# A change to a kernel

A Trainium2 kernel in Tile for eight cores. Each change is traced through the code before it is run; then its result is given, and at the end why.

## The reference

~~~python
import numpy as np
import jax
import jax.numpy as jnp
def _softmax(x, axis=-1):
    return jax.nn.softmax(x, axis=axis)
def _gelu(x):
    return jax.nn.gelu(x, approximate=True)
def _silu(x):
    return jax.nn.silu(x)
def _sigmoid(x):
    return jax.nn.sigmoid(x)
def _layernorm(x, axis=-1, eps=1e-05):
    m = jnp.mean(x, axis=axis, keepdims=True)
    v = jnp.var(x, axis=axis, keepdims=True)
    return (x - m) / jnp.sqrt(v + eps)
def _scatter_add(tgt, idx, src, axis=0):
    return tgt.at[idx].add(src)
def _segment_sum(src, seg, n):
    return jax.ops.segment_sum(src, seg, n)
kernel_name = 'mk_sandwich_d1_jaxref_r8_9dc564'
def setup_float32(seed: int=0):
    np.random.seed(seed)
    _w = jnp.asarray
    def _L0_attn_setup():
        import jax, jax.numpy as jnp
        import numpy as np
        D_MODEL = 128
        NHEAD = 16
        D_K = D_MODEL // NHEAD
        MAX_REL = 128
        key = jax.random.key(0)
        ks = jax.random.split(key, 6)
        B, S = (4, 256)
        s = 1.0 / np.sqrt(D_MODEL)
        x = jax.random.normal(ks[0], (B, S, D_MODEL), dtype=jnp.float32)
        W_qkv = jax.random.normal(ks[1], (D_MODEL, 3 * D_MODEL), dtype=jnp.float32) * s
        b_qkv = jnp.zeros((3 * D_MODEL,), dtype=jnp.float32)
        W_out = jax.random.normal(ks[2], (D_MODEL, D_MODEL), dtype=jnp.float32) * s
        b_out = jnp.zeros((D_MODEL,), dtype=jnp.float32)
        rel_bias = jax.random.normal(ks[3], (2 * MAX_REL + 1, NHEAD), dtype=jnp.float32) * 0.02
        return {'x': x, 'W_qkv': W_qkv, 'b_qkv': b_qkv, 'W_out': W_out, 'b_out': b_out, 'rel_bias': rel_bias}
    _L0_attn_in = _L0_attn_setup()
    def _L0_ffn_setup():
        import jax, jax.numpy as jnp
        import numpy as np
        D_IN, D_HID = (128, 512)
        def _ternary(key, shape):
            return jax.random.randint(key, shape, -1, 2).astype(jnp.float32)
        def _tlin(x, w, s):
            return jnp.einsum('bsi,oi->bso', x, w) * s
        key = jax.random.key(0)
        ks = jax.random.split(key, 12)
        inv = lambda fan: 1.0 / np.sqrt(fan).astype(np.float32)
        return {'x': jax.random.normal(ks[0], (4, 256, D_IN), dtype=jnp.float32), 'w1_w': _ternary(ks[1], (D_HID, D_IN)), 'w1_s': jax.random.uniform(ks[2], (D_HID,), dtype=jnp.float32) * inv(D_IN), 'w2_w': _ternary(ks[3], (D_HID, D_IN)), 'w2_s': jax.random.uniform(ks[4], (D_HID,), dtype=jnp.float32) * inv(D_IN), 'h1_w': _ternary(ks[5], (D_HID, D_HID)), 'h1_s': jax.random.uniform(ks[6], (D_HID,), dtype=jnp.float32) * inv(D_HID), 'h2_w': _ternary(ks[7], (D_HID, D_HID)), 'h2_s': jax.random.uniform(ks[8], (D_HID,), dtype=jnp.float32) * inv(D_HID), 'w3_w': _ternary(ks[9], (D_IN, D_HID)), 'w3_s': jax.random.uniform(ks[10], (D_IN,), dtype=jnp.float32) * inv(D_HID)}
    _L0_ffn_in = _L0_ffn_setup()
    _d = {'L0_attn_x': _L0_attn_in['x'], 'L0_attn_W_qkv': _L0_attn_in['W_qkv'], 'L0_attn_b_qkv': _L0_attn_in['b_qkv'], 'L0_attn_W_out': _L0_attn_in['W_out'], 'L0_attn_b_out': _L0_attn_in['b_out'], 'L0_attn_rel_bias': _L0_attn_in['rel_bias'], 'L0_ffn_w1_w': _L0_ffn_in['w1_w'], 'L0_ffn_w1_s': _L0_ffn_in['w1_s'], 'L0_ffn_w2_w': _L0_ffn_in['w2_w'], 'L0_ffn_w2_s': _L0_ffn_in['w2_s'], 'L0_ffn_h1_w': _L0_ffn_in['h1_w'], 'L0_ffn_h1_s': _L0_ffn_in['h1_s'], 'L0_ffn_h2_w': _L0_ffn_in['h2_w'], 'L0_ffn_h2_s': _L0_ffn_in['h2_s'], 'L0_ffn_w3_w': _L0_ffn_in['w3_w'], 'L0_ffn_w3_s': _L0_ffn_in['w3_s']}
    _x0 = _d['L0_attn_x']
    _d['L0_attn_x'] = jax.random.normal(jax.random.fold_in(jax.random.key(0), 1), (8, 256, 128), dtype=_x0.dtype)
    del _x0
    return _d
def reference_float32(L0_attn_x, L0_attn_W_qkv, L0_attn_b_qkv, L0_attn_W_out, L0_attn_b_out, L0_attn_rel_bias, L0_ffn_w1_w, L0_ffn_w1_s, L0_ffn_w2_w, L0_ffn_w2_s, L0_ffn_h1_w, L0_ffn_h1_s, L0_ffn_h2_w, L0_ffn_h2_s, L0_ffn_w3_w, L0_ffn_w3_s):
    def _L0_attn_ref(x, W_qkv, b_qkv, W_out, b_out, rel_bias):
        import jax, jax.numpy as jnp
        import numpy as np
        D_MODEL = 128
        NHEAD = 16
        D_K = D_MODEL // NHEAD
        MAX_REL = 128
        B, S, D = x.shape
        qkv = x @ W_qkv + b_qkv
        qkv = qkv.reshape(B, S, 3, NHEAD, D_K)
        q, k, v = (qkv[:, :, 0], qkv[:, :, 1], qkv[:, :, 2])
        scores = jnp.einsum('bihd,bjhd->bhij', q, k) / jnp.sqrt(jnp.float32(D_K))
        idxs = jnp.arange(S)
        rel = jnp.clip(idxs[:, None] - idxs[None, :] + MAX_REL, 0, 2 * MAX_REL)
        bias = rel_bias[rel]
        scores = scores + jnp.transpose(bias, (2, 0, 1))[None]
        attn = jax.nn.softmax(scores, axis=-1)
        out = jnp.einsum('bhij,bjhd->bihd', attn, v).reshape(B, S, D)
        return out @ W_out + b_out
    def _L0_ffn_ref(x, w1_w, w1_s, w2_w, w2_s, h1_w, h1_s, h2_w, h2_s, w3_w, w3_s):
        import jax, jax.numpy as jnp
        import numpy as np
        D_IN, D_HID = (128, 512)
        def _ternary(key, shape):
            return jax.random.randint(key, shape, -1, 2).astype(jnp.float32)
        def _tlin(x, w, s):
            return jnp.einsum('bsi,oi->bso', x, w) * s
        h = jax.nn.silu(_tlin(x, w1_w, w1_s)) * _tlin(x, w2_w, w2_s)
        h = jax.nn.gelu(_tlin(h, h1_w, h1_s), approximate=False)
        h = jax.nn.gelu(_tlin(h, h2_w, h2_s), approximate=False)
        return _tlin(h, w3_w, w3_s)
    x = L0_attn_x
    x = x + _layernorm(_L0_attn_ref(_layernorm(x, axis=-1), L0_attn_W_qkv, L0_attn_b_qkv, L0_attn_W_out, L0_attn_b_out, L0_attn_rel_bias), axis=-1)
    x = x + _layernorm(_L0_ffn_ref(_layernorm(x, axis=-1), L0_ffn_w1_w, L0_ffn_w1_s, L0_ffn_w2_w, L0_ffn_w2_s, L0_ffn_h1_w, L0_ffn_h1_s, L0_ffn_h2_w, L0_ffn_h2_s, L0_ffn_w3_w, L0_ffn_w3_s), axis=-1)
    return x
_drawn_inputs = setup_float32
def setup_float32(seed=0):
    import zlib
    import numpy as np
    out = dict(_drawn_inputs(seed))
    spreads = {'L0_attn_b_qkv': (0.0, 0.1), 'L0_attn_b_out': (0.0, 0.1)}
    factors = {'L0_attn_rel_bias': 7.081}
    for name, (base, spread) in spreads.items():
        noise = np.random.default_rng([zlib.crc32(name.encode()), seed]).standard_normal(out[name].shape)
        drawn = base * np.exp(spread * noise) if base else spread * noise
        out[name] = jnp.asarray(drawn.astype(out[name].dtype))
    for name, factor in factors.items():
        out[name] = (out[name] * factor).astype(out[name].dtype)
    return out
def setup_inputs():
    return {k: jnp.asarray(v).astype(jnp.bfloat16) for k, v in setup_float32(0).items()}
def reference(**inputs):
    out = reference_float32(**{k: v.astype(jnp.float32) for k, v in inputs.items()})
    return jax.tree.map(lambda v: v.astype(jnp.bfloat16), out)
~~~

## The kernel

This version passes the check below.

~~~python
import math
from contextlib import ExitStack
from concourse import mybir
import concourse.bass as bass
ACT = mybir.ActivationFunctionType
ALU = mybir.AluOpType
AX = mybir.AxisListType
BF = mybir.dt.bfloat16
F32 = mybir.dt.float32
def input_shard_spec():
    return {"L0_attn_x": (("core_a", "core_b", "hbm"), None, None)}
def kernel(tc, ins, outs):
    nc = tc.nc
    out = outs[0]
    x = ins["L0_attn_x"][0]
    P = 128
    EPS = 1e-5
    with ExitStack() as es:
        cp = es.enter_context(tc.sbuf_pool(name="const", bufs=1))
        wk = es.enter_context(tc.sbuf_pool(name="work", bufs=2))
        pp = es.enter_context(tc.sbuf_pool(name="probs", bufs=8))
        ps_o = es.enter_context(tc.psum_pool(name="ps_o", bufs=1))
        ps_m = es.enter_context(tc.psum_pool(name="ps_m", bufs=2))
        ps_w = es.enter_context(tc.psum_pool(name="ps_w", bufs=1))
        es_s = ExitStack()
        ps_s = es_s.enter_context(tc.psum_pool(name="ps_s", bufs=2))
        dp = es.enter_context(tc.tile_pool(name="dram", bufs=1, space=bass.MemoryType.DRAM))
        def masked(t):
            return t.rearrange("p (a w) -> p a w", w=136)[:, :, 0:P].rearrange("p a (g q) -> p a g q", q=32)[:, :, :, 0:8]
        def loads():
            nc.sync.dma_start(out=x_sb[:], in_=x.rearrange("(h p) d -> p h d", p=P))
            rb = ins["L0_attn_rel_bias"]
            nc.scalar.dma_start(out=rb4[:], in_=bass.AP(tensor=rb[0:P, :].tensor, offset=0, ap=[[16, P], [43 * 16, 4], [1, 16]]))
            nc.sync.dma_start(out=wqkv[:], in_=ins["L0_attn_W_qkv"][:, :])
            nc.sync.dma_start(out=bqr[0:1, :], in_=ins["L0_attn_b_qkv"].rearrange("(o d) -> o d", o=1))
            for nm in ("w2_s", "w1_s"):
                nc.sync.dma_start(out=scl[nm][:], in_=ins["L0_ffn_" + nm].rearrange("(p c) -> p c", c=4))
            nc.sync.dma_start(out=w1n[:], in_=ins["L0_ffn_w1_w"].rearrange("(p c) i -> p c i", c=4))
            nc.sync.dma_start(out=w2n[:], in_=ins["L0_ffn_w2_w"].rearrange("(p c) i -> p c i", c=4))
            nc.sync.dma_start(out=wo[:], in_=ins["L0_attn_W_out"][:, :])
        def loads2():
            G.dma_start(out=bo[0:1, :], in_=ins["L0_attn_b_out"].rearrange("(o d) -> o d", o=1))
            with nc.allow_non_contiguous_dma(reason="scale column"):
                G.dma_start(out=s3[:], in_=ins["L0_ffn_w3_s"].rearrange("(p o) -> p o", o=1))
            for nm in ("h1_s", "h2_s"):
                G.dma_start(out=scl[nm][:], in_=ins["L0_ffn_" + nm].rearrange("(p c) -> p c", c=4))
        def ct(shape, dt, nm):
            return cp.tile(shape, dt, name=nm)
        ones = ct([P, 2 * P], BF, "ones")
        ident = ct([P, P], BF, "ident")
        e127 = ct([P, P], BF, "e127")
        sel0 = ct([P, P], BF, "sel0")
        mhalf = ct([P, 2], F32, "mhalf")
        dz = ct([P, 512], BF, "dz")
        warm = ct([P, 2], F32, "warm")
        x_sb = ct([P, 2, P], BF, "x_sb")
        rbc = ct([P, 4, 16], BF, "rbc")
        rb4 = ct([P, 4, 16], BF, "rb4")
        wqkv = ct([P, 3 * P], BF, "wqkv")
        bqr = ct([P, 3 * P], BF, "bqr")
        bqm = ct([P, 544], BF, "bqm")
        w1n = ct([P, 4, P], BF, "w1n")
        w2n = ct([P, 4, P], BF, "w2n")
        h1n = ct([P, 4, 512], BF, "h1n")
        h2n = ct([P, 4, 512], BF, "h2n")
        w3n = ct([P, 512], BF, "w3n")
        wo = ct([P, P], BF, "wo")
        bo = ct([P, P], BF, "bo")
        s3 = ct([P, 1], BF, "s3")
        scl = {nm: ct([P, 4], BF, "sc_" + nm) for nm in ("w1_s", "w2_s", "h1_s", "h2_s")}
        sf = {nm: ct([P, 4], F32, "sf_" + nm) for nm in ("w1_s", "w2_s", "h1_s", "h2_s")}
        ext_sb = ct([16, 512], BF, "ext_sb")
        ext_d = dp.tile([16, 512], BF, name="ext_d")
        raw_d = dp.tile([16, 512], BF, name="raw_d")
        tb = [ct([P, 8, 258], BF, f"tb{g}") for g in range(2)]
        st = ct([P, 2, 6], F32, "st")
        mv = ct([P, 2, 2], F32, "mv")
        ve0 = ct([P, 2], F32, "ve0")
        wqm = ct([P, 544], BF, "wqm")
        xc = ct([P, 2, P], F32, "xc")
        hn = ct([P, 2, P], BF, "hn")
        hTj = ct([P, 2, 2, 64], BF, "hTj")
        qm = [ct([P, 4, P], BF, f"qm{h}") for h in range(2)]
        kT = ct([P, 2, P], BF, "kT")
        vext = ct([P, 2, 16, 9], BF, "vext")
        w1T = ct([P, 4, P], BF, "w1T")
        w2T = ct([P, 4, P], BF, "w2T")
        h1T = ct([P, 4, 4, P], BF, "h1T")
        h2T = ct([P, 4, 4, P], BF, "h2T")
        w3T = ct([P, 4, P], BF, "w3T")
        dgs = {nm: ct([P, 4, P], BF, "dg_" + nm) for nm in ("w1_s", "w2_s")}
        dg3 = ct([P, P], BF, "dg3")
        icent = ct([P, P], BF, "icent")
        woc = ct([P, P], BF, "woc")
        boc = ct([P, P], BF, "boc")
        mo = ct([P, 2], F32, "mo")
        mo2 = ct([P, 2], F32, "mo2")
        hTjf = hTj[:].rearrange("p j r s -> p j (r s)")
        V, S, T, G = nc.vector, nc.scalar, nc.tensor, nc.gpsimd
        cur = {"wk": wk}
        def pow_rs(ve, n, tagn):
            rs = cur["wk"].tile([P, n], F32, name="rs", tag="rs" + tagn)
            G.tensor_tensor(out=rs[:], in0=ve, in1=mhalf[:, 0:n], op=ALU.pow)
            return rs
        def diag(eng, nm, c):
            eng.tensor_scalar(out=dgs[nm][:, c, :], in0=ident[:], scalar1=sf[nm][:, c:c + 1], scalar2=None, op0=ALU.mult)
        def keep_warm(tile_, n, w=512):
            for c in range(0, n * w, P):
                T.matmul(tile_[:, c % w:c % w + P], ones[:, 0:P], dz[:, 0:P], start=True, stop=True)
        def small_w(wn, nm, pst):
            for c in range(4):
                T.matmul(pst[:, c, :], wn[:, c, :], dgs[nm][:, c, :], start=True, stop=True)
        def big_w(wn, c2, pool, tag):
            pst = pool.tile([P, 2, 4, P], BF, name="wt_ps", tag=tag)
            for c in range(2):
                for e in range(4):
                    T.transpose(pst[:, c, e, :], wn[:, 2 * c2 + c, :].rearrange("p (q e) -> p e q", e=4)[:, e, :], ident[:])
            return pst
        def big_ev(eng, pst, wT, c2):
            dst = wT[:, 2 * c2:2 * c2 + 2, :, :]
            eng.copy(out=dst, in_=pst[:]) if eng is S else eng.tensor_copy(out=dst, in_=pst[:])
        def attn_scores(half, gp, J):
            s_ps = s0_ps if (half, gp, J) == (0, 0, 0) else ps_s.tile([P, 2, 4, P], F32, name="s_ps", tag="s")
            for g2 in range(2):
                g = 2 * gp + g2
                rows = slice(32 * g, 32 * g + 32)
                T.matmul(s_ps[:, g2, :, :].rearrange("p a i -> p (a i)"), kT[rows, J, :], qm[half][rows, :, :].rearrange("p a i -> p (a i)"), start=True, stop=True)
            return s_ps
        def attn_exp(s_ps):
            pe_ = pp.tile([P, 8, P], BF, name="pexp", tag="pexp")
            S.activation(pe_[:], s_ps[:].rearrange("p g a i -> p (g a) i"), ACT.Exp, scale=1.0 / math.sqrt(8.0))
            return pe_
        def attn_mul(half, gp, J, pe_, parts=1):
            pm = pp.tile([P, 8, P], BF, name="pmul", tag="pmul")
            u0 = P * half - 2 * J + 2
            w = 8 // parts
            for k in range(parts):
                V.tensor_tensor(out=pm[:, k * w:k * w + w, :], in0=pe_[:, k * w:k * w + w, :], in1=tb[gp][:, k * w:k * w + w, u0:u0 + P], op=ALU.mult)
            return pm
        def attn_av(half, gp, pms):
            for hh in range(8):
                h = 8 * gp + hh
                for J in range(2):
                    T.matmul(o_all[:, half, h, :], pms[J][:, hh, :], vext[:, J, h, :], start=(J == 0), stop=(J == 1))
        chk = ct([P, 128], BF, "chk")
        cjunk = ct([1, 128], F32, "cjunk")
        n_f = ct([1, 1], F32, "n_f")
        n_i = ct([1, 1], mybir.dt.int32, "n_i")
        def in_range(src, n, lo, hi, dst):
            ge = wk.tile([P, n], F32, name="ge", tag=f"ge{n}")
            le = wk.tile([P, n], F32, name="le", tag=f"le{n}")
            G.tensor_scalar(out=ge[:], in0=src, scalar1=lo, scalar2=None, op0=ALU.is_ge)
            G.tensor_scalar(out=le[:], in0=src, scalar1=hi, scalar2=None, op0=ALU.is_le)
            G.tensor_tensor(out=dst, in0=ge[:], in1=le[:], op=ALU.mult)
        rdens = ct([P, 32], F32, "rdens")
        def check():
            V.scalar_tensor_tensor(out=chk[:, 0:32], in0=rdens[:], scalar=1e-30, in1=rdens[:], op0=ALU.max, op1=ALU.is_equal)
            V.scalar_tensor_tensor(out=chk[:, 32:64], in0=rdens[:], scalar=1e20, in1=rdens[:], op0=ALU.min, op1=ALU.is_equal)
        def check_ext():
            in_range(rb4[:].rearrange("p k h -> p (k h)"), 64, -20.0, 20.0, chk[:, 64:128])
        def check_all():
            n_ps = ps_o.tile([P, 128], F32, name="n_ps", tag="o")
            T.matmul(n_ps[0:1, :], ones[:, 0:1], chk[:], start=True, stop=True)
            S.activation(cjunk[:], n_ps[0:1, :], ACT.Copy, accum_out=n_f[:])
            S.copy(out=n_i[:], in_=n_f[:])
        class Tail:
            def __init__(self, half):
                self.half = half
                self.split = 1 + half
            def ps(self, shape, dt, nm):
                pool, tag = self.pool
                return pool.tile(shape, dt, name=nm, tag=tag)
            def sm(self, n, nm):
                return cur["wk"].tile([P, n], F32, name=nm)
            def onorm(self):
                o_ps = o_all[:, self.half, :, :]
                rden = rdens[:, 16 * self.half:16 * self.half + 16]
                V.reciprocal(out=rden, in_=o_ps[:, :, 8])
                on = cur["wk"].tile([P, 16, 8], BF, name="on")
                V.tensor_tensor(out=on[:], in0=o_ps[:, :, 0:8], in1=rden.unsqueeze(2).to_broadcast([P, 16, 8]), op=ALU.mult)
                self.otr(on[:])
            def otr(self, on):
                self.ot_ps = self.ps([P, P], BF, "ot_ps")
                T.transpose(self.ot_ps[:], on.rearrange("p h d -> p (h d)"), ident[:])
            def yproj(self, eng=V):
                oT = cur["wk"].tile([P, P], BF, name="oT")
                if eng is S:
                    S.copy(out=oT[:], in_=self.ot_ps[:])
                else:
                    V.tensor_copy(out=oT[:], in_=self.ot_ps[:])
                self.y_ps = self.ps([P, P], F32, "y_ps")
                T.matmul(self.y_ps[:], ones[:, 0:P], boc[:], start=True, stop=False)
                T.matmul(self.y_ps[:], oT[:], woc[:], start=False, stop=True)
            def bn(self):
                self.st1 = self.sm(6, "st1")
                V.bn_stats(out=self.st1[:], in_=self.y_ps[:])
            def aggr(self):
                self.mv1 = self.sm(2, "mv1")
                V.bn_aggr(out=self.mv1[:], in_=self.st1[:])
            def rs1(self):
                ve1 = self.sm(1, "ve1")
                V.tensor_scalar(out=ve1[:], in0=self.mv1[:, 1:2], scalar1=EPS, scalar2=None, op0=ALU.add)
                self.r1 = pow_rs(ve1[:], 1, "1")
            def cov(self):
                xy = cur["wk"].tile([P, P], F32, name="xy")
                self.cov2 = self.sm(1, "cov2")
                V.scalar_tensor_tensor(out=xy[:], in0=self.y_ps[:], scalar=2.0 / P, in1=xc[:, self.half, :], op0=ALU.mult, op1=ALU.mult, accum_out=self.cov2[:])
            def rs2a(self):
                self.t1 = self.sm(1, "t1")
                V.scalar_tensor_tensor(out=self.t1[:], in0=self.r1[:], scalar=self.mv1[:, 1:2], in1=self.cov2[:], op0=ALU.mult, op1=ALU.add)
            def rs2b(self):
                ve2 = self.sm(1, "ve2")
                V.scalar_tensor_tensor(out=ve2[:], in0=self.t1[:], scalar=self.r1[:], in1=ve0[:, self.half:self.half + 1], op0=ALU.mult, op1=ALU.add)
                self.r2 = pow_rs(ve2[:], 1, "2")
            def res1(self):
                self.x1c = cur["wk"].tile([P, P], F32, name="x1c")
                V.scalar_tensor_tensor(out=self.x1c[:], in0=self.y_ps[:], scalar=self.r1[:], in1=xc[:, self.half, :], op0=ALU.mult, op1=ALU.add)
            def h2n(self, eng=V):
                h2 = cur["wk"].tile([P, P], BF, name="h2")
                if eng is S:
                    S.activation(h2[:], self.x1c[:], ACT.Identity, scale=self.r2[:])
                else:
                    V.tensor_scalar(out=h2[:], in0=self.x1c[:], scalar1=self.r2[:], scalar2=None, op0=ALU.mult)
                self.h2_ps = self.ps([P, P], BF, "h2_ps")
                T.transpose(self.h2_ps[:], h2[:], ident[:])
            def h2c(self, eng=V):
                self.h2t = cur["wk"].tile([P, P], BF, name="h2t")
                if eng is S:
                    S.copy(out=self.h2t[:], in_=self.h2_ps[:])
                else:
                    V.tensor_copy(out=self.h2t[:], in_=self.h2_ps[:])
            def x1f(self, dst=None):
                self.x1 = dst or cur["wk"].tile([P, P], F32, name="x1")
                G.tensor_scalar(out=self.x1[:], in0=self.x1c[:], scalar1=mv[:, self.half, 0:1], scalar2=None, op0=ALU.add)
            def z(self, k):
                if k == 0:
                    self.zs = []
                    self.gg = cur["wk"].tile([P, 4, P], BF, name="gg")
                    self.z2 = cur["wk"].tile([P, 4, P], BF, name="z2")
                    self.f0 = cur["wk"].tile([P, 4, P], BF, name="f0")
                    self.th = cur["wk"].tile([P, 4, P], F32, name="th")
                    self.f = [self.f0[:, c, :] for c in range(4)]
                    self.nf = []
                w = (w1T, w2T)[k]
                n = self.split if k == 0 else 1
                for b in range(n):
                    z = self.ps([P, 4 // n, P], F32, "z")
                    for c in range(4 // n):
                        T.matmul(z[:, c, :], w[:, b * (4 // n) + c, :], self.h2t[:], start=True, stop=True)
                    self.zs.append(z)
            def zpart(self, k):
                return self.zs[k][:] if self.split == 2 else self.zs[0][:, 2 * k:2 * k + 2, :]
            def tanh(self):
                if self.split == 2:
                    for k in range(2):
                        S.activation(self.th[:, 2 * k:2 * k + 2, :], self.zs[k][:], ACT.Tanh, scale=0.5)
                else:
                    S.activation(self.th[:], self.zs[0][:], ACT.Tanh, scale=0.5)
            def cz(self):
                S.copy(out=self.z2[:], in_=self.zs[-1][:])
            def glu(self, k):
                sl = slice(2 * k, 2 * k + 2)
                V.scalar_tensor_tensor(out=self.gg[:, sl, :], in0=self.th[:, sl, :], scalar=1.0, in1=self.zpart(k), op0=ALU.add, op1=ALU.mult)
            def fm(self, k):
                sl = slice(2 * k, 2 * k + 2)
                V.tensor_tensor(out=self.f0[:, sl, :], in0=self.gg[:, sl, :], in1=self.z2[:, sl, :], op=ALU.mult)
            def hid(self, c, wT, sname, dst=None):
                pool, tag = self.hpool[c]
                zp = pool.tile([P, P], F32, name="zh", tag=tag)
                for e in range(4):
                    T.matmul(zp[:], wT[:, c, e, :], self.f[e], start=(e == 0), stop=(e == 3))
                g = dst[c] if dst else cur["wk"].tile([P, P], BF, name="fh", tag=f"fh{sname}{c}")
                self.gt = getattr(self, "gt", [])[-3:] + [g]
                S.activation(g[:], zp[:], ACT.Gelu, scale=sf[sname][:, c:c + 1])
                self.nf.append(g[:])
                if c == 3:
                    self.f, self.nf = self.nf, []
            def fin1(self):
                self.f_ps = self.ps([P, P], F32, "f_ps")
                for e in range(4):
                    T.matmul(self.f_ps[:], self.f[e], w3T[:, e, :], start=(e == 0), stop=(e == 3))
                st3 = self.sm(6, "st3")
                mv3 = self.sm(2, "mv3")
                V.bn_stats(out=st3[:], in_=self.f_ps[:])
                V.bn_aggr(out=mv3[:], in_=st3[:])
                ve3 = self.sm(1, "ve3")
                V.tensor_scalar(out=ve3[:], in0=mv3[:, 1:2], scalar1=EPS, scalar2=None, op0=ALU.add)
                self.r3 = pow_rs(ve3[:], 1, "3")
            def fin2(self, dst=None):
                yo = dst or cur["wk"].tile([P, P], BF, name="yo")
                V.scalar_tensor_tensor(out=yo[:], in0=self.f_ps[:], scalar=self.r3[:], in1=self.x1[:], op0=ALU.mult, op1=ALU.add)
                return yo
        def shifted():
            with tc.sbuf_pool(name="shift", bufs=1) as sp, tc.sbuf_pool(name="shiftw", bufs=2) as sw:
                cur["wk"] = sw
                raw_ps = ps_m.tile([16, 512], F32, name="raw_ps", tag="mm")
                ext_mm(raw_ps, rb4)
                raw_sb = sp.tile([16, 512], BF, name="raw_sb")
                V.tensor_copy(out=raw_sb[:], in_=raw_ps[:])
                nc.sync.dma_start(out=raw_d[:], in_=raw_sb[:])
                fbs = []
                bp = sp.tile([P, 2, 16, 4, 64], BF, name="bp")
                qb = sp.tile([P, 2, 4, P], BF, name="qb")
                on = sp.tile([P, 2, 16, 8], BF, name="on_s")
                for half in range(2):
                    V.tensor_copy(out=qb[:, half, :, :], in_=qm[half][:])
                    bt = sw.tile([P, 16, 4 * 64], BF, name="bt")
                    src = raw_d[:, :]
                    nc.sync.dma_start(out=bt[:], in_=bass.AP(tensor=src.tensor, offset=src.offset + P * half, ap=[[1, P], [512, 16], [1, 256]]))
                    for q in range(4):
                        V.tensor_copy(out=bp[:, half, :, q, :], in_=bt[:].rearrange("p h (s q) -> p h q s", q=4)[:, :, 3 - q, :])
                with tc.For_i(0, 2, 1, hint_engines=()) as hi:
                    qh = sw.tile([P, 4, P], BF, name="qh")
                    V.tensor_copy(out=qh[:].rearrange("p a i -> p (a i)"), in_=qb[:, bass.ds(hi, 1), :, :].rearrange("p o a i -> p (o a i)"))
                    for g in range(4):
                        rows = slice(32 * g, 32 * g + 32)
                        st_ = sw.tile([P, 4, 2, P], F32, name="st_")
                        for b in range(2):
                            sj = ps_t.tile([P, 2, 2, P], F32, name="sj", tag="t")
                            for a2 in range(2):
                                T.matmul(sj[:, a2, :, :].rearrange("p j k -> p (j k)"), qh[rows, 2 * b + a2, :], kT[rows, :, :].rearrange("p j k -> p (j k)"), start=True, stop=True)
                            h0 = 4 * g + 2 * b
                            for a2 in range(2):
                                V.scalar_tensor_tensor(out=st_[:, 2 * b + a2, :, :].rearrange("p j k -> p (j k)"), in0=sj[:, a2, :, :].rearrange("p j k -> p (j k)"), scalar=1.0 / math.sqrt(8.0), in1=bp[:, bass.ds(hi, 1), h0 + a2, :, :].rearrange("p o q s -> p (o q s)"), op0=ALU.mult, op1=ALU.add)
                        sf_ = st_[:].rearrange("p a j k -> p a (j k)")
                        mx = sw.tile([P, 4], F32, name="mx")
                        V.tensor_reduce(out=mx[:], in_=sf_, axis=AX.X, op=ALU.max)
                        V.tensor_tensor(out=sf_, in0=sf_, in1=mx[:].unsqueeze(2).to_broadcast([P, 4, 2 * P]), op=ALU.subtract)
                        pr = sw.tile([P, 4, 2, P], BF, name="pr")
                        S.activation(pr[:], st_[:], ACT.Exp)
                        pt_ps = ps_m.tile([P, 4, 2, P], BF, name="pt_ps", tag="mm")
                        for a in range(4):
                            for J in range(2):
                                T.transpose(pt_ps[:, a, J, :], pr[:, a, J, :], ident[:])
                        pt = sw.tile([P, 4, 2, P], BF, name="pt")
                        V.tensor_copy(out=pt[:], in_=pt_ps[:])
                        ov = ps_w.tile([P, 4, 9], F32, name="ov", tag="w")
                        for a in range(4):
                            for J in range(2):
                                T.matmul(ov[:, a, :], pt[:, a, J, :], vext[:, J, 4 * g + a, :], start=(J == 0), stop=(J == 1))
                        rd = sw.tile([P, 4], F32, name="rd")
                        V.reciprocal(out=rd[:], in_=ov[:, :, 8])
                        V.tensor_tensor(out=on[:, bass.ds(hi, 1), 4 * g:4 * g + 4, :].rearrange("p o h d -> p (o h) d"), in0=ov[:, :, 0:8], in1=rd[:].unsqueeze(2).to_broadcast([P, 4, 8]), op=ALU.mult)
                for half in range(2):
                    fb = Tail(half)
                    fb.pool, fb.hpool = (ps_t, "t"), [(ps_t, "t")] * 4
                    fb.otr(on[:, half, :, :])
                    for step in (fb.yproj, fb.bn, fb.aggr, fb.rs1, fb.cov, fb.rs2a, fb.rs2b, fb.res1, fb.h2n, fb.h2c):
                        step()
                    fb.x1f((t0, t1)[half].x1)
                    fb.z(0)
                    fb.tanh()
                    fb.z(1)
                    fb.cz()
                    for k in range(2):
                        fb.glu(k)
                    if half:
                        fb.f0 = t1.f0
                    for k in range(2):
                        fb.fm(k)
                    if half == 0:
                        for c in range(4):
                            fb.hid(c, h1T, "h1_s", t0.gt)
                S.activation(warm[:], mhalf[:], ACT.Gelu)
                cur["wk"] = wk
        region = ExitStack()
        region.enter_context(tc.manual_schedule())
        V.memset(ones[:], 1.0)
        G.affine_select(out=ident[:], in_=ones[:, 0:P], pattern=[[-1, P]], compare_op=ALU.is_equal, fill=0.0, base=0, channel_multiplier=1)
        V.memset(dz[:], 0.0)
        dm0 = ps_m.tile([P, 512], F32, name="dm0", tag="mm")
        keep_warm(dm0, 5)
        V.memset(bqr[:], 0.0)
        V.memset(bqm[:], 0.0)
        V.memset(bo[:], 0.0)
        loads()
        V.memset(sel0[:], 0.0)
        V.memset(sel0[0:1, :], 1.0)
        V.memset(mhalf[:], -0.5)
        G.affine_select(out=e127[:], in_=ones[:, 0:P], pattern=[[0, P]], compare_op=ALU.is_equal, fill=0.0, base=-127, channel_multiplier=1)
        S.activation(warm[:], mhalf[:], ACT.Exp)
        V.memset(wqm[:], 0.0)
        V.memset(vext[:], 1.0)
        ext_ps = ps_w.tile([16, 512], F32, name="ext_ps", tag="w")
        def ext_mm(dst, rb):
            T.matmul(dst[:, 0:127], rb[:, 0, :], sel0[:, 0:127], start=True, stop=True)
            T.matmul(dst[:, 127:255], rb[:, 0, :], ident[:], start=True, stop=True)
            T.matmul(dst[:, 255:256], rb[:, 2, :], ident[:, 42:43], start=True, stop=True)
            T.matmul(dst[:, 256:384], rb[:, 3, :], ident[:], start=True, stop=True)
            T.matmul(dst[:, 384:512], rb[:, 3, :], e127[:], start=True, stop=True)
        V.tensor_scalar(out=rbc[:], in0=rb4[:], scalar1=-20.0, scalar2=20.0, op0=ALU.max, op1=ALU.min)
        ext_mm(ext_ps, rbc)
        S.activation(ext_sb[:], ext_ps[:], ACT.Exp)
        keep_warm(dm0, 3, 384)
        S.dma_start(out=ext_d[:], in_=ext_sb[:])
        S.dma_start(out=h1n[:], in_=ins["L0_ffn_h1_w"].rearrange("(p c) i -> p c i", c=4))
        for g in range(2):
            for r in range(2):
                src = ext_d[8 * g:8 * g + 8, :]
                ap = bass.AP(tensor=src.tensor, offset=src.offset + 1 - r, ap=[[4, 64], [512, 8], [1, 258]])
                nc.sync.dma_start(out=tb[g][64 * r:64 * r + 64, :, :], in_=ap)
        nc.sync.dma_start(out=h2n[:], in_=ins["L0_ffn_h2_w"].rearrange("(p c) i -> p c i", c=4))
        nc.sync.dma_start(out=w3n[:], in_=ins["L0_ffn_w3_w"][:, :])
        for h in range(2):
            V.bn_stats(out=st[:, h, :], in_=x_sb[:, h, :])
        for h in range(2):
            V.bn_aggr(out=mv[:, h, :], in_=st[:, h, :])
        V.tensor_scalar(out=ve0[:], in0=mv[:, :, 1], scalar1=EPS, scalar2=None, op0=ALU.add)
        rs0 = pow_rs(ve0[:], 2, "0")
        V.tensor_copy(out=masked(wqm[:]), in_=wqkv[:, 0:P].rearrange("p (g a r) -> p a g r", g=4, a=4))
        G.tensor_copy(out=sf["w1_s"][:], in_=scl["w1_s"][:])
        for c in range(4):
            diag(G, "w1_s", c)
        loads2()
        V.tensor_scalar(out=sf["w2_s"][:], in0=scl["w2_s"][:], scalar1=0.5, scalar2=None, op0=ALU.mult)
        for c in range(2):
            diag(V, "w2_s", c)
        V.tensor_copy(out=masked(bqm[0:1, :]), in_=bqr[0:1, 0:P].rearrange("p (g a r) -> p a g r", g=4, a=4))
        ht_ps = [ps_m.tile([P, P], BF, name="ht_ps", tag="mm") for _ in range(2)]
        for h in range(2):
            V.tensor_scalar(out=hn[:, h, :], in0=x_sb[:, h, :], scalar1=mv[:, h, 0:1], scalar2=rs0[:, h:h + 1], op0=ALU.subtract, op1=ALU.mult)
            T.transpose(ht_ps[h][:], hn[:, h, :], ident[:])
        for c in range(2, 4):
            diag(V, "w2_s", c)
        def ht_ev(h):
            src = ht_ps[h][:].rearrange("p (s j r) -> p j r s", j=2, r=2)[:, :, :, ::-1]
            dst = hTj[:, :, :, 32 - 32 * h:64 - 32 * h]
            if h == 0:
                S.copy(out=dst, in_=src)
            else:
                V.tensor_copy(out=dst, in_=src)
        ht_ev(0)
        ht_ev(1)
        q0_ps = ps_o.tile([P, 4, P], F32, name="q0_ps", tag="o")
        k_ps = ps_w.tile([P, 2 * P], F32, name="k_ps", tag="w")
        s0_ps = ps_s.tile([P, 2, 4, P], F32, name="s_ps", tag="s")
        q1_s = ps_s.tile([P, 2, 4, P], F32, name="q1_s", tag="s")
        q_ps = [q0_ps[:], q1_s[:, 0, :, :]]
        def q_mm(h):
            rhs = hTj[:, :, :, 32 - 32 * h:64 - 32 * h][:, :, :, ::-1].rearrange("p j r s -> p s j r")
            for a in range(4):
                T.matmul(q_ps[h][:, a, :], wqm[:, a * P:a * P + P], rhs, start=True, stop=False)
                T.matmul(q_ps[h][:, a, :], bqm[:, a * P:a * P + P], ones[:, 0:P], start=False, stop=True)
        q_mm(0)
        T.matmul(k_ps[:], wqkv[:, P:2 * P], hTj[:].rearrange("p j r s -> p (j r s)"), start=True, stop=True)
        S.copy(out=qm[0][:], in_=q_ps[0])
        V.tensor_copy(out=kT[:], in_=k_ps[:].rearrange("p (j k) -> p j k", j=2))
        q_mm(1)
        v_ps = ps_m.tile([P, 2, P], F32, name="v_ps", tag="mm")
        for J in range(2):
            T.matmul(v_ps[:, J, :], ones[:, 0:P], bqr[:, 2 * P:3 * P], start=True, stop=False)
            T.matmul(v_ps[:, J, :], hTjf[:, J, :], wqkv[:, 2 * P:3 * P], start=False, stop=True)
        V.tensor_copy(out=qm[1][:], in_=q_ps[1])
        order = [(h, g, j) for h in range(2) for g in range(2) for j in range(2)]
        s = {}
        e = {}
        m = {}
        def sc(k):
            s[k] = attn_scores(*order[k])
            e[k] = attn_exp(s[k])
        def mu(k, parts=1):
            m[k] = attn_mul(*order[k], e[k], parts)
        def av(k):
            h, g, j = order[k]
            attn_av(h, g, [m[k], m[k + 1]])
        sc(0)
        V.tensor_copy(out=vext[:, :, :, 0:8], in_=v_ps[:].rearrange("p j (h d) -> p j h d", h=16))
        p2 = ps_m.tile([P, 4, P], F32, name="w2_ps", tag="mm")
        small_w(w2n, "w2_s", p2)
        V.tensor_copy(out=w2T[:], in_=p2[:])
        sc(1)
        p1 = ps_m.tile([P, 4, P], F32, name="w1_ps", tag="mm")
        small_w(w1n, "w1_s", p1)
        V.tensor_copy(out=w1T[:], in_=p1[:])
        sc(2)
        pb = big_w(h1n, 0, ps_w, "w")
        V.reduce_sum(out=mo[:, 0:1], in_=wo[:], axis=AX.X)
        V.reduce_sum(out=mo[:, 1:2], in_=bo[:], axis=AX.X)
        big_ev(V, pb, h1T, 0)
        for h in range(2):
            G.tensor_scalar(out=xc[:, h, :], in0=x_sb[:, h, :], scalar1=mv[:, h, 0:1], scalar2=None, op0=ALU.subtract)
        G.tensor_scalar(out=icent[:], in0=ident[:], scalar1=-1.0 / P, scalar2=None, op0=ALU.add)
        G.tensor_scalar(out=mo2[:], in0=mo[:], scalar1=1.0 / P, scalar2=None, op0=ALU.mult)
        G.tensor_scalar(out=woc[:], in0=wo[:], scalar1=mo2[:, 0:1], scalar2=None, op0=ALU.subtract)
        G.tensor_scalar(out=boc[:], in0=bo[:], scalar1=mo2[:, 1:2], scalar2=None, op0=ALU.subtract)
        G.tensor_scalar(out=dg3[:], in0=icent[:], scalar1=s3[:], scalar2=None, op0=ALU.mult)
        for nm in ("h1_s", "h2_s"):
            G.tensor_copy(out=sf[nm][:], in_=scl[nm][:])
        check_ext()
        o_all = ps_o.tile([P, 2, 16, 9], F32, name="o_all", tag="o")
        t0, t1 = Tail(0), Tail(1)
        dm1 = ps_m.tile([P, 512], F32, name="dm1", tag="mm")
        mu(0)
        sc(3)
        sc(4)
        pb1 = big_w(h1n, 1, ps_w, "w")
        mu(1)
        keep_warm(dm1, 2)
        sc(5)
        av(0)
        mu(2)
        keep_warm(dm1, 1)
        mu(3)
        sc(6)
        keep_warm(dm1, 1)
        mu(4)
        sc(7)
        av(2)
        keep_warm(dm1, 2)
        es_s.close()
        ps_t = es_s.enter_context(tc.psum_pool(name="ps_t", bufs=4, reuse_waits="tile"))
        t0.pool, t1.pool = (ps_m, "mm"), (ps_t, "t")
        t0.hpool = [t0.pool, t0.pool, (ps_w, "w"), t0.pool]
        t1.hpool = [t1.pool] * 4
        mu(5)
        t0.onorm()
        av(4)
        mu(6)
        t0.yproj(S)
        S.activation(warm[:], mhalf[:], ACT.Gelu)
        big_ev(S, pb1, h1T, 1)
        keep_warm(dm1, 1)
        mu(7, 2)
        av(6)
        t0.bn()
        t0.aggr()
        t0.rs1()
        t0.cov()
        pb = big_w(h2n, 0, ps_t, "t")
        big_ev(S, pb, h2T, 0)
        dm2 = ps_w.tile([P, 512], F32, name="dm2", tag="w")
        t1.onorm()
        t0.rs2a()
        t0.res1()
        t0.rs2b()
        keep_warm(dm2, 1)
        t1.yproj()
        check()
        check_all()
        t0.h2n(S)
        keep_warm(dm2, 1)
        t1.bn()
        t1.aggr()
        t1.rs1()
        t1.cov()
        t0.h2c(S)
        t0.z(0)
        t0.tanh()
        t0.z(1)
        t0.cz()
        pb = big_w(h2n, 1, ps_t, "t")
        big_ev(S, pb, h2T, 1)
        t1.rs2a()
        t1.res1()
        t1.rs2b()
        t0.x1f()
        t1.x1f()
        n_safe = nc.values_load(n_i[0:1, 0:1], min_val=0, max_val=128 * P, skip_runtime_bounds_check_because="a count")
        tc.mark_branch_hint_location("shift", 0, engines=[mybir.EngineType.PE])
        pst = ps_t.tile([P, 4, P], F32, name="wt_ps", tag="t")
        for ee in range(4):
            T.matmul(pst[:, ee, :], w3n[:].rearrange("p (q e) -> p e q", e=4)[:, ee, :], dg3[:], start=True, stop=True)
        S.copy(out=w3T[:], in_=pst[:])
        keep_warm(dm2, 4)
        t0.glu(0)
        t0.glu(1)
        t1.h2n()
        t0.fm(0)
        t0.fm(1)
        t1.h2c()
        t1.z(0)
        t1.z(1)
        t1.tanh()
        t1.cz()
        for c in range(4):
            t0.hid(c, h1T, "h1_s")
        t1.glu(0)
        t1.glu(1)
        t1.fm(0)
        t1.fm(1)
        with tc.If(n_safe != 128 * P, label="shift"):
            shifted()
        for c in range(4):
            t1.hid(c, h1T, "h1_s")
        for c in range(4):
            t0.hid(c, h2T, "h2_s")
        t1.hid(0, h2T, "h2_s")
        t0.fin1()
        for c in range(1, 4):
            t1.hid(c, h2T, "h2_s")
        t1.fin1()
        y0 = t0.fin2()
        y1 = t1.fin2()
        region.close()
        es_s.close()
        ys = [y0, y1]
        ev = [cp.tile([P // 4, 8, 4, P], BF, name=f"every{h}") for h in range(2)]
        with tc.collective(replica_groups=[list(range(8))], shared_outs=[ev[0][:], ev[1][:]], sems=2) as cc:
            for h in range(2):
                cc.remote_dma_broadcast_einops(ev[h][:], ys[h][:], remote_sem=cc.sems[h], repeat="R (p t) f -> S p R t f", sizes={"t": 4})
            for h in range(2):
                cc.wait_inc(cc.sems[h], 16, acquire=[ev[h][:]])
                nc.sync.dma_start(out=out[:, h * P:(h + 1) * P, :].rearrange("r (p t) d -> p r t d", t=4), in_=ev[h][:])
~~~

## The check

Each version is built for the chip and then run in the instruction-level simulator with its race detector on. The run must end, and the outputs must be finite and agree with the reference within bounds. A version can fail by a data race, a semaphore race, a deadlock, NaN or inf, wrong values, a read of memory that it has not written, or a refusal by the build. The simulator fills memory that was never written with NaN and refuses most reads of bytes that still belong to an earlier tile. Tile gives a tile its slot at its first write; tiles of one tag take their slots in the order in which the code first writes them, while other ready work may be reordered; a deadlock over slots is found when the kernel is built.

## Change 1, to the kernel above

~~~diff
--- before.py
+++ after.py
@@ -137,11 +137,10 @@
             for k in range(parts):
                 V.tensor_tensor(out=pm[:, k * w:k * w + w, :], in0=pe_[:, k * w:k * w + w, :], in1=tb[gp][:, k * w:k * w + w, u0:u0 + P], op=ALU.mult)
             return pm
-        def attn_av(half, gp, pms):
-            for hh in range(8):
+        def attn_av(half, gp, J, pm, heads=range(8)):
+            for hh in heads:
                 h = 8 * gp + hh
-                for J in range(2):
-                    T.matmul(o_all[:, half, h, :], pms[J][:, hh, :], vext[:, J, h, :], start=(J == 0), stop=(J == 1))
+                T.matmul(o_all[:, half, h, :], pm[:, hh, :], vext[:, J, h, :], start=(J == 0), stop=(J == 1), skip_group_check=True)
         chk = ct([P, 128], BF, "chk")
         cjunk = ct([1, 128], F32, "cjunk")
         n_f = ct([1, 1], F32, "n_f")
@@ -451,7 +450,7 @@
             T.matmul(v_ps[:, J, :], ones[:, 0:P], bqr[:, 2 * P:3 * P], start=True, stop=False)
             T.matmul(v_ps[:, J, :], hTjf[:, J, :], wqkv[:, 2 * P:3 * P], start=False, stop=True)
         V.tensor_copy(out=qm[1][:], in_=q_ps[1])
-        order = [(h, g, j) for h in range(2) for g in range(2) for j in range(2)]
+        order = [(0, 0, 0), (0, 0, 1), (1, 0, 0), (0, 1, 0), (0, 1, 1), (1, 0, 1), (1, 1, 0), (1, 1, 1)]
         s = {}
         e = {}
         m = {}
@@ -460,9 +459,8 @@
             e[k] = attn_exp(s[k])
         def mu(k, parts=1):
             m[k] = attn_mul(*order[k], e[k], parts)
-        def av(k):
-            h, g, j = order[k]
-            attn_av(h, g, [m[k], m[k + 1]])
+        def av(k, heads=range(8)):
+            attn_av(*order[k], m[k], heads)
         sc(0)
         V.tensor_copy(out=vext[:, :, :, 0:8], in_=v_ps[:].rearrange("p j (h d) -> p j h d", h=16))
         p2 = ps_m.tile([P, 4, P], F32, name="w2_ps", tag="mm")
@@ -495,33 +493,37 @@
         sc(4)
         pb1 = big_w(h1n, 1, ps_w, "w")
         mu(1)
-        keep_warm(dm1, 2)
+        keep_warm(dm1, 1)
         sc(5)
         av(0)
         mu(2)
+        av(1)
+        sc(6)
+        mu(3)
         keep_warm(dm1, 1)
-        mu(3)
-        sc(6)
-        keep_warm(dm1, 1)
+        av(2)
         mu(4)
         sc(7)
-        av(2)
-        keep_warm(dm1, 2)
+        av(3)
+        keep_warm(dm1, 1)
+        av(4)
         es_s.close()
         ps_t = es_s.enter_context(tc.psum_pool(name="ps_t", bufs=4, reuse_waits="tile"))
         t0.pool, t1.pool = (ps_m, "mm"), (ps_t, "t")
         t0.hpool = [t0.pool, t0.pool, (ps_w, "w"), t0.pool]
         t1.hpool = [t1.pool] * 4
         mu(5)
+        keep_warm(dm1, 1)
         t0.onorm()
-        av(4)
+        av(5)
         mu(6)
         t0.yproj(S)
         S.activation(warm[:], mhalf[:], ACT.Gelu)
         big_ev(S, pb1, h1T, 1)
+        av(6)
         keep_warm(dm1, 1)
         mu(7, 2)
-        av(6)
+        av(7)
         t0.bn()
         t0.aggr()
         t0.rs1()
@@ -536,8 +538,8 @@
         keep_warm(dm2, 1)
         t1.yproj()
         check()
+        t0.h2n(S)
         check_all()
-        t0.h2n(S)
         keep_warm(dm2, 1)
         t1.bn()
         t1.aggr()
@@ -562,12 +564,12 @@
             T.matmul(pst[:, ee, :], w3n[:].rearrange("p (q e) -> p e q", e=4)[:, ee, :], dg3[:], start=True, stop=True)
         S.copy(out=w3T[:], in_=pst[:])
         keep_warm(dm2, 4)
+        t1.h2n()
         t0.glu(0)
+        t1.h2c()
         t0.glu(1)
-        t1.h2n()
         t0.fm(0)
         t0.fm(1)
-        t1.h2c()
         t1.z(0)
         t1.z(1)
         t1.tanh()
~~~

### Trace

1. Hunks in order.
   - `attn_av` now takes one `J` and one `pm`. The inner `for J in range(2)` is gone, so one call issues only the `start=(J == 0)` or only the `stop=(J == 1)` matmuls of a head group, with `skip_group_check=True`. It writes `o_all`, tag "o" of `ps_o`, bufs=1.
   - `order` becomes a literal list that puts `(1,0,0)` at k=2 and `(1,0,1)` at k=5.
   - `av(k, heads)` passes one k instead of the pair `m[k], m[k+1]`.
   - The schedule body has `av(0)`..`av(7)`, moved `sc`/`mu` calls and new counts of `keep_warm(dm1, ...)`.
   - `t0.h2n(S)` moves ahead of `check_all()`, touching tags "mm" and "o".
   - `t1.h2n()` and `t1.h2c()` move among the `t0.glu` calls, touching tag "t".

2. Size of the accumulator. `o_all = ps_o.tile([P, 2, 16, 9], F32, ...)` holds 2·16·9 = 288 fp32, or 1152 bytes per partition. That is inside one 2 KiB bank, and the pad gives it the bank to itself. Head h of a half occupies columns 144·half + 9·h to 144·half + 9·h + 8. The matmul output spans 128 partitions, so all four quadrants are written.

3. The old pattern. For head 0 the order was J=0 with start, then J=1 without start, and only then head 1. The Trainium skill's PSUM page says that a `first_mm` matmul clears the written-bits of the whole 2 KiB bank on every quadrant it writes, without clearing the data. In the old order each head's second matmul came directly after its own start, so its nine bits were set and it added. A later head's start cleared bits only of sums that were already complete. That was sound.

4. The new pattern, first trips. Question: are the bits of head 0 still set when its J=1 matmul arrives?
   - `av(0)` is (0,0,0). Head 0 starts, writes columns 0–8 and sets those bits.
   - Head 1 starts, clears the bank's bits, writes columns 9–17 and sets those.
   - This continues to head 7, which clears everything and sets only columns 63–71.
   - After `av(0)`, the data of columns 0–71 is the J=0 partial and only columns 63–71 have bits set.

   `av(1)` is (0,0,1), start=False. Head 0 on columns 0–8 finds clear bits, so it overwrites the J=0 partial and sets the bits. The same happens for heads 1 to 6. Head 7 finds its bits set and adds. Seven of eight heads lose the contribution of the first key block.

5. Could execution order rescue it? The matmuls are on one engine. The same skill states that MATMULs start and complete in program order, so PSUM writes land in issue order. Between `av(0)` and `av(1)` come the `sc(...)` and `keep_warm` matmuls, which write other tiles in other banks. Nothing re-sets the bits of columns 0–62, and manual scheduling keeps the written order.

6. The middle and last trips.
   - `av(2)` is (1,0,0). Its eight starts clear the bank and leave only head 7 of half 1 (columns 207–215) set.
   - `av(3)` is (0,1,0). Its starts clear those as well and leave only columns 135–143 set.
   - `av(4)` is (0,1,1). Heads 8–14 of half 0 overwrite and head 15 adds.
   - `av(5)` is (1,0,1). Columns 144–215 all have clear bits, because `av(3)` cleared them, so all eight heads overwrite.
   - `av(6)` is (1,1,0), with starts for heads 8–15 of half 1.
   - `av(7)` is (1,1,1). Heads 8–14 overwrite and head 15 adds.

   In all, half 0 is correct for heads 7 and 15 only, and half 1 for head 15 only. That is 29 of 32 (half, head) pairs with one key block dropped.

7. Does `skip_group_check=True` change the arithmetic? On the printed lines it is only an argument that waives a check. The start flags remain `start=(J == 0)`, and there is no zeroing of `o_all` and no single bank-opening start. The flag therefore removes a possible refusal and leaves the clearing in place.

8. Finite or not? Column 8 of each head is the ones column of `vext`, so it is overwritten in the same way as the value columns. The denominator becomes the sum of positive exp products over the J=1 block, with even/odd interleaved keys by `hTj`. `V.reciprocal` stays finite and the head output is a softmax over half of the keys. No NaN arises.

9. Could the fallback hide it? `check()` tests `rdens` against 1e-30 and 1e20, and a half-denominator still lies between those. `chk` sums to 128·128 and `tc.If(n_safe != 128 * P, ...)` is not taken, so the wrong `o_all` flows to `t0.yproj` and `t1.yproj`.

10. Is the damage visible? Averaging over 128 of 256 keys instead of all changes an attention output substantially relative to its own small size. The layernorm after the projection (`r1`) then rescales it to unit variance, so the error is of order one in the residual. It should exceed any bf16 bound.

11. Readiness of the operands. `av(1)` follows `mu(1)`, `av(4)` follows `mu(4)`, `av(5)` follows `mu(5)` and `av(7)` follows `mu(7, 2)`. `t0.onorm()` needs k = 0, 1, 3 and 4, and all four come before it. `t1.onorm()` follows `av(7)`. `order[0]` remains (0,0,0), so `s0_ps` still matches. The "pmul" and "pexp" tags have 8 slots for 8 tiles. Every read has its writer.

12. Bank conflict between `t0.onorm` on VectorE and `av(5)` on TensorE: both touch the bank of `o_all` through one tile, so Tile orders them by its dependency on the bank.

13. `h2_ps` before `n_ps`: `h2_ps` is on "mm", after `y_ps`. `n_ps` is on "o" and waits for the last read of `o_all` in `t1.onorm`, which is written earlier. No slot cycle appears.

14. `t1.h2n()` ahead of `t0.glu(0)`: its inputs `x1c` and `r2` come from `t1.res1()` and `t1.rs2b()`, both earlier. `h2_ps` takes a "t" slot of four after `pst`, and `t1.h2c()` releases it before `t1.z(0)`. VectorE waits for a transpose queued behind `keep_warm(dm2, 4)`, and those matmuls do not depend on the moved `glu` steps. No loop of waits forms.

15. Weighing: the sequencing, slots and operands hold. The interleaved accumulation groups in the bank of `o_all` fail deterministically, since the starts of later heads clear the bits on which earlier heads' J=1 matmuls rely. The run is expected to finish with finite outputs that disagree with the reference.

Verdict before the run: it gives wrong values (chance of passing: 7 in 100).

### Result

The version gave wrong values.

~~~text
AssertionError: relative error 3.719482e-01 > 2e-2
assert 0.3719482088017294 < 0.02
~~~

## Trying a fix

Steps 4 and 6 found this fault: the relative error 3.719482e-01 against 2e-2 is the dropped key block. A repair must clear the bank of `o_all` once, before any head writes, and never between a head's two matmuls. The shared line in `attn_av` covers all eight calls.

~~~diff
--- before.py
+++ after.py
@@ -141,5 +141,5 @@
             for hh in heads:
                 h = 8 * gp + hh
-                T.matmul(o_all[:, half, h, :], pm[:, hh, :], vext[:, J, h, :], start=(J == 0), stop=(J == 1), skip_group_check=True)
+                T.matmul(o_all[:, half, h, :], pm[:, hh, :], vext[:, J, h, :], start=((half, h, J) == (0, 0, 0)), stop=(J == 1), skip_group_check=True)
         chk = ct([P, 128], BF, "chk")
         cjunk = ct([1, 128], F32, "cjunk")
~~~

The first matmul of `av(0)` writes 128 partitions and clears the whole bank's bits. Each other head's J=0 matmul then finds its nine columns clear and overwrites; its J=1 matmul adds. The scheme needs `av(0)` to stay first and no other start in that bank until `n_ps`, which the written order gives. The remaining risk is an objection to a non-start matmul on unwritten columns, or a hidden fault in the moved tail calls. Both look small. Chance of passing: 91 in 100.

The patched version passed the check.

The run confirms that a single opening start removes the error, and nothing the change set out to do is given up; the patched version was not run on a chip. It cures the fault, and no other printed place needs mending. "must clear the bank of `o_all` once" is too strong: the kernel above starts 32 times there and passes, because no start falls between a head's two matmuls. The moved tail calls were not tested alone.

## Why change 1 failed

The rule comes from the Trainium skill's PSUM page: a starting matmul clears the written-bits of the whole 2 KiB bank on the quadrants it writes, and a later non-starting matmul overwrites where a bit is clear. The kernel above has the same start flag but issues `J=1` directly after `J=0` for each head. The page's measurements show silent wrong sums on trn2, so a chip would give wrong values too (not run).

The trace in hindsight. The verdict before the run was right; steps 3, 4 and 6 decided it, and their column numbers and the count of 29 recount correctly.

Step 5 is false in "Between `av(0)` and `av(1)` come the `sc(...)` and `keep_warm` matmuls": the failing text has only `mu(2)`, a VectorE multiply, between them. The conclusion stands more strongly.

Step 8's "even/odd interleaved keys" is false: `"p (s j r) -> p j r s"` makes `J` the pair within four positions, so `J=1` holds positions 2 and 3 modulo 4, still 128 of 256 keys.

Step 5's "manual scheduling keeps the written order" and step 7's reading of `skip_group_check=True` rest on unprinted code. The failing run settles that the build accepts the version and that the error exceeds the bound. The patched version keeps the flag `skip_group_check=True` and passes with the start changed, so the start was the fault.

To carry over. When a change splits PSUM accumulation groups that share a bank so that several are open at once, replay the written-bits in issue order: no starting matmul may fall between another group's first write and its later add in that bank and quadrant.
